# A change to a kernel

A Trainium2 kernel in raw Bass. Each change is traced through the code before it is run; then its result is given, and at the end why.

## The inputs

From the reference program:

~~~python
kernel_name = 'mk_seq_preln_d1_jaxref_r4_f6ece6'
~~~

The reference program's inputs, by name, type and shape:

~~~text
L0_attn_x: float32 [2, 2048, 256]
L0_attn_W1q: float32 [256, 256]
L0_attn_b1q: float32 [256]
L0_attn_W2q: float32 [256, 256]
L0_attn_b2q: float32 [256]
L0_attn_W1k: float32 [256, 256]
L0_attn_b1k: float32 [256]
L0_attn_W2k: float32 [256, 256]
L0_attn_b2k: float32 [256]
L0_attn_W1v: float32 [256, 256]
L0_attn_b1v: float32 [256]
L0_attn_W2v: float32 [256, 256]
L0_attn_b2v: float32 [256]
L0_attn_ln_w: float32 [256]
L0_attn_ln_b: float32 [256]
L0_ffn_tile_sigs: float32 [8, 32]
L0_ffn_W: float32 [8, 256, 256]
L0_ffn_b: float32 [8, 256]
~~~

## The kernel

This version passes the check below. Parts that the changes do not touch are left out, as marked.

~~~python
from contextlib import ExitStack
import concourse.bass as bass
from concourse import mybir
F32 = mybir.dt.float32
F32R = mybir.dt.float32r
I32 = mybir.dt.int32
ALU = mybir.AluOpType
ACT = mybir.ActivationFunctionType
AX_X = mybir.AxisListType.X
P = 128
NB = 2
T = 2048
C = 256
KC = C // P
GT = 512
CH = GT // P
PER = T // GT
STEPS = NB * PER
LAST = STEPS - 1
NT = 8
DP = 32
LOW = 32
EPS = 1e-5
# ... lines 24 to 34 stand in the diff
SPLITS = PER * CH - 1
ROUTED = 25
def mk_seq_kernel(nc, x, w1, w2, bias_cols, rows3, sigs2, ffn_w, ffn_b, pe, out):
    sorted_rows = nc.dram_tensor("sorted_rows", [SLOTS * P, ROW], F32, kind="Internal").ap()
    slot_rows = sorted_rows.rearrange("(n p) d -> n p d", p=P)
    x_gbp = x.rearrange("b (g c p) d -> b g p c d", p=P, c=CH)
    out_rows = out.rearrange("b s d -> (b s) d")
    with ExitStack() as ctx:
        def sb(name, shape, dt=F32):
            return ctx.enter_context(nc.sbuf_tensor(name, shape, dt))
        def ps(name):
            return ctx.enter_context(nc.psum_tensor(name, [P, 512], F32))
        def sem(name):
            return ctx.enter_context(nc.semaphore(name))
        w_stage = sb("w_stage", [P, 6, KC, C])
        w_sp = sb("w_sp", [P, 6, 2, KC, C], F32R)
        wf = sb("wf", [P, NT, 2, KC * C], F32R)
        b_cols = sb("b_cols", [P, 5, KC])
        b1c = b_cols[:, 0:3]
        b2c = b_cols[:, 3:5]
        row_stage = sb("row_stage", [P, 3, C])
        lnw_row, lnb_row, b2v_row = [row_stage[:, i] for i in range(3)]
        warm = sb("warm", [P, 1])
        ident = sb("ident", [P, P])
        tril = sb("tril", [P, P])
        half = sb("half", [P, CH])
        xt = [sb(f"xt{i}", [P, CH, C]) for i in range(2)]
        xres = [sb(f"xres{i}", [P, CH, ROW]) for i in range(2)]
# ... lines 63 to 70 left out
        k32 = sb("k32", [P, KC, GT])
        v32 = sb("v32", [P, CH, C])
        sc32 = sb("sc32", [P, GT])
        xnT = sb("xnT", [P, 2, KC, GT], F32R)
        qT = sb("qT", [P, 2, KC, GT], F32R)
        kT = sb("kT", [P, 2, KC, GT], F32R)
# ... lines 77 to 79 left out
        state = sb("state", [P, 2, KC * C], F32R)
        cen = sb("cen", [P, CH, C])
        st2 = sb("st2", [P, CH, 6])
        mv2 = sb("mv2", [P, CH, 2])
        ve2 = sb("ve2", [P, CH])
        rs2 = sb("rs2", [P, CH])
        st3 = sb("st3", [P, CH, 6])
        mv3 = sb("mv3", [P, CH, 2])
        ve3 = sb("ve3", [P, CH])
        nm3 = sb("nm3", [P, CH])
# ... lines 90 to 93 left out
        w_ps = ps("w_ps")
# ... lines 95 to 125 left out
        k_hi = sem("k_hi")
        k_lo = sem("k_lo")
# ... lines 128 to 143 left out
        var2 = sem("var2")
        rstd2 = sem("rstd2")
        x1_made = sem("x1_made")
        stat3 = sem("stat3")
        aggr3 = sem("aggr3")
        var3 = sem("var3")
        rstd3 = sem("rstd3")
        shift3 = sem("shift3")
        row_out = [sem(f"row_out{i}") for i in range(2)]
        sgn = sb("sgn", [2 * DP, 2, NT])
        sgn_r = sb("sgn_r", [2 * DP, NT], F32R)
        sig_in = sb("sig_in", [2 * DP, NT])
        bias_raw = [sb(f"bias_raw{i}", [LOW + 1, C]) for i in range(2)]
        bias_hl = sb("bias_hl", [P, NT * C], F32R)
        ones_r = sb("ones_r", [P, P], F32R)
        blank = sb("blank", [P, ROW])
# ... lines 160 to 162 left out
        def carve(*dims):
# ... lines 164 to 167 left out
            assert carved[0] <= 4 * KC * C
# ... lines 169 to 171 left out
        rsc = carve(NT, NJ)
        req = carve(NT, NJ)
        rcand = carve(NT, NJ)
        onehot = carve(NT, NJ)
        ranks = carve(2, NT, NJ)
        incl = carve(NT, NJ)
        before = carve(NT, NJ)
        place = carve(NT, NJ)
        slot_t = carve(NT, NJ)
        blk_gt = carve(NT, NJ)
        past = carve(NSLOT, NT)
# ... lines 183 to 187 left out
        revt = sb("revt", [P, NT, NJ])
        keep = sb("keep", [P, NT, NJ])
        blk_edge = sb("blk_edge", [P, NT, NJ])
        slot_no = sb("slot_no", [P, NSLOT, NT])
        keep8 = sb("keep8", [P, NT])
        sums8 = sb("sums8", [P, 3, NT])
        nblk, ends, starts = [sums8[:, i] for i in range(3)]
        tile_f = sb("tile_f", [P, NSLOT])
        tile_i = sb("tile_i", [1, NSLOT], I32)
# ... lines 197 to 202 left out
        H_ROWS = 6 * GT // ROW
        T_ROWS = 12 * GT // ROW
        ALL_ROWS = H_ROWS + T_ROWS
        REUSED = SLOTS - ALL_ROWS
        in_hT = sb("slot_rows", [P, T_ROWS, ROW])
        def row_buf(n):
            i = n % ALL_ROWS
            if i < H_ROWS:
                return in_h32[:, i * ROW:i * ROW + ROW]
# ... lines 212 to 218 left out
        def y_bank(n):
            return [ring[2], w_ps][n % 2] if n < NSLOT else [o_ps[0], ring[2], o_ps[1], w_ps][n % 4]
# ... lines 221 to 226 left out
        rv = sem("rv")
        rp = sem("rp")
        wf_t = sem("wf_t")
        wf_hi = sem("wf_hi")
        wf_lo = sem("wf_lo")
# ... lines 232 to 240 left out
        y_ps = sem("y_ps")
# ... lines 242 to 247 left out
        def cols(c):
            return slice(c * P, (c + 1) * P)
# ... lines 250 to 256 left out
        def _(sp):
# ... lines 258 to 278 left out
            for s in range(LAST):
# ... lines 280 to 283 left out
                if s + 2 < NT:
# ... lines 285 to 295 left out
            sp.wait_ge(fill, FILLS * LAST + 14)
            for n in range(H_ROWS, NSLOT):
# ... lines 298 to 300 left out
            for n in range(NSLOT, SLOTS):
# ... lines 302 to 305 left out
        def _(te):
            def mm3(o, lhs, rhs, start=True, stop=True, check=False):
                n = len(lhs)
                for k in range(n):
                    for i, (a, c) in enumerate(SPLIT):
                        last = te.matmul(o, lhs[k][a], rhs[k][c], start=start and k == 0 and i == 0,
                                         stop=stop and k == n - 1 and i == 2, skip_group_check=check)
                return last
            def wpair(m, k, n0, n1):
                return [w_sp[:, m, a, k, n0:n1] for a in range(2)]
            def front_transposes(s, first):
                te.wait_ge(xn_done, s + 1)
                for k in range(KC):
                    if not first:
                        te.wait_ge(v_sum if k else ktok_lo, 2 * s)
# ... lines 321 to 328 stand in the diff
                        te.wait_ge(w_lo, m // 2 + 1)
                    for k in range(KC):
                        if m == 0:
                            te.wait_ge(xnT_lo, 2 * s + 1 + k)
                        last = mm3(ring[(2 + m) % 3][:, :], [wpair(m // 2, k, m % 2 * P, m % 2 * P + P)],
                                   [[xnT[:, a, k, :] for a in range(2)]], start=k == 0, stop=k == KC - 1)
                    last.then_inc(fill, 1)
            def front_qk(s, which, first):
# ... lines 337 to 340 left out
                for j in (2 * which, 2 * which + 1):
# ... lines 342 to 345 left out
                    mm3(ring[(8 + j) % 3][:, :], [wpair(3 + which, k, j % 2 * P, j % 2 * P + P) for k in range(KC)],
                        [[hT[:, 2 * which + k, a, :] for a in range(2)] for k in range(KC)]).then_inc(fill, 1)
            def front_v(s, first):
# ... lines 349 to 352 left out
                for j in range(2):
# ... lines 354 to 357 left out
                    for c in (2 * j, 2 * j + 1):
                        last = mm3(ring[j][:, c % 2 * C:c % 2 * C + C],
                                   [[hT[:, 4 + k, a, cols(c)] for a in range(2)] for k in range(KC)],
                                   [wpair(5, k, 0, C) for k in range(KC)])
                    last.then_inc(fill, 1)
            def front_scores(s):
                te.wait_ge(q_lo, 2 * s + 2)
                te.wait_ge(k_lo, 2 * s + 2)
                if s:
                    te.wait_ge(sc_mask, s)
                for c in range(CH):
                    last = mm3(sc_ps[:, cols(c)], [[kT[:, a, k, cols(c)] for a in range(2)] for k in range(KC)],
                               [[qT[:, a, k, cols(c)] for a in range(2)] for k in range(KC)])
                last.then_inc(scores, 1)
            def front_ktok(s):
                for n in range(2):
# ... lines 374 to 377 left out
                    for i in range(4):
                        last = te.transpose(ring[(14 + n) % 3][:, cols(i)], k32[:, i % 2, cols(2 * n + i // 2)],
                                            ident[:, :])
                    last.then_inc(fill, 1)
            def back_chunk(s, c):
                i = CH * s + c
                if i >= 2:
                    te.wait_ge(o_cen, i - 1)
                o = o_ps[c % 2][:, 0:C]
                seen = has_state(s, c)
                if seen:
                    te.wait_ge(s_lo, splits_before(s, c))
                    mm3(o, [[qT[:, a, k, cols(c)] for a in range(2)] for k in range(KC)],
                        [[state[:, a, k * C:k * C + C] for a in range(2)] for k in range(KC)], stop=False)
                if c == 0:
                    te.wait_ge(v_lo, 2 * s + 2)
                    te.wait_ge(ktok_lo, 2 * s + 2)
                vs = [vtok[:, a, c, :] for a in range(2)]
                if not seen:
                    te.wait_ge(zeroed, s // PER + 1)
                if state_kept(s, c):
                    for k in range(KC):
                        last = mm3(s_ps[:, k * C:k * C + C], [[ktok[:, a, c, cols(k)] for a in range(2)]], [vs],
                                   start=False, check=True)
                    last.then_inc(s_ready, 1)
                if c == 0:
                    te.wait_ge(sc_lo, s + 1)
                mm3(o, [[scT[:, a, cols(c)] for a in range(2)]], [vs], start=not seen).then_inc(o_ready, 1)
            def tile_weights(t):
                te.wait_ge(tile_in[t % 2], 16 * (t // 2) + 16)
                if t:
                    te.wait_ge(wf_lo, t)
                for k in range(KC):
                    for o in range(KC):
                        last = te.transpose(w_ps[:, k * C + o * P:k * C + o * P + P],
                                            tile_stage[t % 2][:, o, cols(k)], ident[:, :])
                last.then_inc(wf_t, 1)
            def route_scores():
                te.wait_ge(rv, 3)
                te.wait_ge(table_in, 16)
                for j in range(NJ):
                    last = te.matmul(sc_ps[:, j * NT:j * NT + NT], peT[:, cols(j)], sgn_r[:, :],
                                     start=True, stop=True)
                last.then_inc(rp, 1)
            def route_counts():
                te.wait_ge(rv, 9)
# ... lines 424 to 438 left out
            te.wait_ge(rv, 10)
            front_scores(0)
            for s in range(LAST):
                front_transposes(s + 1, False)
                back_chunk(s, 0)
# ... lines 444 to 459 stand in the diff
                if n >= 3:
                    te.wait_ge(xb_lo, n - 2)
                elif n == 0:
                    te.wait_ge(ktok_lo, 2 * STEPS)
                elif n == 1:
                    te.wait_ge(v_sum, 2 * STEPS)
                else:
                    te.wait_ge(sc_mask, STEPS)
                for k in range(KC):
# ... lines 469 to 475 stand in the diff
                    te.wait_ge(y_done, y_before(n) + 1)
                te.matmul(y, ones_r[:, :], bias_hl[:, bass.ds(t * C, C)], start=True, stop=False)
                mm3(y, [[xb_all[:, n % XB, a, cols(k)] for a in range(2)] for k in range(KC)],
                    [[wf[:, bass.ds(t, 1), a, k * C:k * C + C].rearrange("p t c -> p (t c)") for a in range(2)]
                     for k in range(KC)], start=False).then_inc(y_ps, 1)
            def slots(ns):
                for n in ns:
                    if n + 2 < SLOTS:
                        slot_transposes(n + 2)
# ... lines 485 to 498 stand in the diff
        def _(act):
            act.dma_start(sig_in[:, :], sigs2).then_inc(sigs_in, 16)
            act.dma_start(b_cols[:, :, :].rearrange("p a k -> p (a k)"), bias_cols).then_inc(small_in, 16)
            act.dma_start(row_stage[:, :, :], rows3.partition_broadcast(P)).then_inc(small_in, 16)
            act.wait_ge(consts, 3)
            nc.scalar.activation(warm[:, :], half[:, 0:1], ACT.Gelu)
            def xnT_rounded(s):
                for k in range(KC):
                    act.wait_ge(fill, FILLS * s + 1 + k)
                    nc.scalar.copy(xnT[:, 0, k, :], ring[k][:, :]).then_inc(xnT_hi, 1)
            def hidden(s, m):
# ... lines 510 to 513 left out
                nc.scalar.copy(hT[:, m, 0, :], h32[:, m, :]).then_inc(h_hi, 1)
# ... lines 515 to 520 left out
            def k_rounded(s):
                for j in range(2):
                    act.wait_ge(fill, FILLS * s + 11 + j)
                    nc.scalar.activation(k32[:, j, :], ring[(10 + j) % 3][:, :], ACT.Identity,
                                         bias=b2c[:, K, j:j + 1]).then_inc(k_full, 1)
                    act.wait_ge(k_full, 2 * s + 1 + j)
                    nc.scalar.copy(kT[:, 0, j, :], k32[:, j, :]).then_inc(k_hi, 1)
            def v_rounded(s):
                for j in range(2):
                    act.wait_ge(v_sum, 2 * s + 1 + j)
                    nc.scalar.copy(vtok[:, 0, 2 * j:2 * j + 2, :], v32[:, 2 * j:2 * j + 2, :]).then_inc(v_hi, 1)
            def scores_rounded(s):
                act.wait_ge(sc_mask, s + 1)
                nc.scalar.copy(scT[:, 0, :], sc32[:, :]).then_inc(sc_hi, 1)
            def ktok_rounded(s):
                for n in range(2):
                    act.wait_ge(fill, FILLS * s + 15 + n)
                    nc.scalar.copy(ktok[:, 0, 2 * n:2 * n + 2, :],
                                   ring[(14 + n) % 3][:, :].rearrange("p (c d) -> p c d", c=2)
                                   ).then_inc(ktok_hi, 1)
            def state_rounded(s, c):
                if state_kept(s, c):
                    act.wait_ge(s_ready, splits_before(s, c) + 1)
                    nc.scalar.copy(state[:, 0, :], s_ps[:, :]).then_inc(s_hi, 1)
            def lead_norm(s, cs):
                if cs[0] == 0:
                    act.wait_ge(shift1, s + 1)
                    act.wait_ge(fill, FILLS * (s - 1) + 2)
                for c in cs:
                    last = nc.scalar.activation(xn[:, c, :], xt[s % 2][:, c, :], ACT.Identity, bias=sh1[:, c:c + 1],
                                                scale=rs1[:, c:c + 1])
                if cs[-1] == CH - 1:
                    last.then_inc(xn_done, 1)
            def tile_rounded(t):
                act.wait_ge(wf_t, t + 1)
                nc.scalar.copy(wf[:, t, 0, :], w_ps[:, :]).then_inc(wf_hi, 1)
                act.wait_ge(bias_set, 1)
                act.wait_ge(bias_in[t % 2], 16 * (t // 2) + 16)
                nc.scalar.copy(bias_hl[0:LOW + 1, t * C:t * C + C], bias_raw[t % 2][:, :]).then_inc(bias_hi, 1)
            for i in range(6):
                if i < 3:
                    act.wait_ge(w_in[i], 16)
                else:
                    act.wait_ge(w_scaled, 1)
                    act.wait_ge(w_in[i], 16)
                nc.scalar.copy(w_sp[:, i, 0, :, :], w_stage[:, i, :, :]).then_inc(w_hi, 1)
# ... lines 567 to 573 left out
            act.dma_start(sorted_rows.rearrange("(n p) d -> p n d", p=P),
                          blank[:, :].unsqueeze(1).broadcast_to([P, SLOTS, ROW])).then_inc(blank_in, 16)
# ... lines 576 to 580 left out
            def slot_norm(n):
# ... lines 582 to 584 left out
                else:
                    act.wait_ge(fill, FILLS * LAST + 2)
                r = row_buf(n)
                nc.scalar.activation(xn[:, n % CH, :], r[:, 0:C], ACT.Identity, bias=r[:, SHIFT:SHIFT + 1],
                                     scale=r[:, RSTD:RSTD + 1]).then_inc(xnb_done, 1)
            def slot_rounded(n):
                act.wait_ge(xb_t, n + 1)
                if n == 0:
                    act.wait_ge(fill, FILLS * LAST + 8)
                nc.scalar.copy(xb_all[:, n % XB, 0, :], t_bank(n)[:, 0:C]).then_inc(xb_hi, 1)
            for s in range(LAST):
                xnT_rounded(s + 1)
                state_rounded(s, 0)
                hidden(s + 1, 0)
                hidden(s + 1, 1)
                state_rounded(s, 1)
# ... lines 601 to 611 stand in the diff
                q_rounded(s + 1)
                k_rounded(s + 1)
# ... lines 614 to 620 stand in the diff
            def slots(ns):
                for n in ns:
                    if n + 3 < SLOTS:
                        slot_norm(n + 3)
                    if n + 2 < SLOTS:
                        slot_rounded(n + 2)
# ... lines 627 to 638 stand in the diff
                dve.wait_ge(x_in[s % 2], 16 * (s // 2 + 1))
                for c in range(CH):
                    nc.vector.bn_stats(st1[:, c, :], xt[s % 2][:, c, :]).then_inc(stat1, 1)
            def lead_var(s):
                dve.wait_ge(stat1, CH * s + CH)
                alone(dve, gate_dve)
                for c in range(CH):
                    last = nc.vector.bn_aggr(mv1[:, c, :], st1[:, c, :])
                last.then_inc(aggr1, 1)
# ... lines 648 to 650 left out
                nc.vector.tensor_scalar(nm1[:, :], mv1[:, :, 0], -1.0, None, ALU.mult)
                nc.vector.tensor_scalar(ve1[:, :], mv1[:, :, 1], EPS, None, ALU.add).then_inc(var1, 1)
            def lead_norm(s):
# ... lines 654 to 656 left out
                for c in range(CH):
                    last = nc.vector.tensor_scalar(xn[:, c, :], xt[s % 2][:, c, :], mv1[:, c, 0:1], rs1[:, c:c + 1],
                                                   ALU.subtract, ALU.mult)
                last.then_inc(xn_done, 1)
            def xnT_rest(s):
                for k in range(KC):
                    dve.wait_ge(xnT_hi, 2 * s + 1 + k)
                    nc.vector.tensor_tensor(xnT[:, 1, k, :], ring[k][:, :], xnT[:, 0, k, :].bitcast(F32),
                                            ALU.subtract).then_inc(xnT_lo, 1)
            def h_rest(s, m):
                dve.wait_ge(h_hi, 6 * s + m + 1)
                nc.vector.tensor_tensor(hT[:, m, 1, :], h32[:, m, :], hT[:, m, 0, :].bitcast(F32),
                                        ALU.subtract).then_inc(h_lo_dve, 1)
            def q_rest(s):
                for j in range(2):
                    dve.wait_ge(q_hi, 2 * s + 1 + j)
# ... lines 673 to 683 stand in the diff
                    nc.vector.tensor_tensor(ktok[:, 1, 2 * n:2 * n + 2, :],
                                            ring[(14 + n) % 3][:, :].rearrange("p (c d) -> p c d", c=2),
                                            ktok[:, 0, 2 * n:2 * n + 2, :].bitcast(F32),
                                            ALU.subtract).then_inc(ktok_lo, 1)
            def v_biased(s, j):
                dve.wait_ge(fill, FILLS * s + 13 + j)
                nc.vector.tensor_tensor(v32[:, 2 * j:2 * j + 2, :], ring[j][:, :].rearrange("p (c d) -> p c d", c=2),
                                        b2v_row[:, :].unsqueeze(1).broadcast_to([P, 2, C]),
                                        ALU.add).then_inc(v_sum, 1)
            def scores_masked(s):
                dve.wait_ge(scores, s + 1)
                nc.vector.tensor_tensor(sc32[:, :].rearrange("p (c i) -> p c i", c=CH),
                                        sc_ps[:, :].rearrange("p (c i) -> p c i", c=CH),
                                        tril[:, :].unsqueeze(1).broadcast_to([P, CH, P]), ALU.mult).then_inc(sc_mask, 1)
            def scores_rest(s):
                dve.wait_ge(sc_hi, s + 1)
                nc.vector.tensor_tensor(scT[:, 1, :], sc32[:, :], scT[:, 0, :].bitcast(F32),
                                        ALU.subtract).then_inc(sc_lo, 1)
            def state_cleared():
                nc.vector.memset(s_ps[:, :], 0.0).then_inc(zeroed, 1)
            def state_rest(s, c):
                if state_kept(s, c):
                    dve.wait_ge(s_hi, splits_before(s, c) + 1)
                    nc.vector.tensor_tensor(state[:, 1, :], s_ps[:, :], state[:, 0, :].bitcast(F32),
                                            ALU.subtract).then_inc(s_lo, 1)
                    if s == PER - 1 and c == CH - 2:
                        dve.wait_ge(s_lo, SPLITS)
                        state_cleared()
            def out_centred(s, c):
                i = CH * s + c
                o = o_ps[c % 2][:, 0:C]
                dve.wait_ge(o_ready, i + 1)
                nc.vector.bn_stats(st2[:, c, :], o).then_inc(o_stat, 1)
                dve.wait_ge(o_stat, i + 1)
                alone(dve, gate_dve)
                nc.vector.bn_aggr(mv2[:, c, :], st2[:, c, :]).then_inc(o_aggr, 1)
# ... lines 720 to 750 stand in the diff
                                        ALU.subtract).then_inc(wf_lo, 1)
                dve.wait_ge(bias_hi, t + 1)
                nc.vector.tensor_tensor(bias_hl[LOW:LOW + 1, t * C:t * C + C], bias_raw[t % 2][LOW:LOW + 1, :],
                                        bias_hl[LOW:LOW + 1, t * C:t * C + C].bitcast(F32),
                                        ALU.subtract).then_inc(bias_lo, 1)
            done = [0]
            def link(ins):
                done[0] += 1
                ins.then_inc(rv, 1)
                dve.wait_ge(rv, done[0])
            def over_t(a):
                return a.unsqueeze(1).broadcast_to([P, NT, NJ])
            def over_j(a):
                return a.unsqueeze(2).broadcast_to([P, NT, NJ])
            def by_j(a):
                return a.rearrange("p t j -> p j t")
            def route_signs():
# ... lines 768 to 770 left out
                link(nc.vector.tensor_tensor(sgn_r[:, :], sgn[:, 0, :], sgn[:, 1, :], ALU.subtract))
            def route_argmax():
                dve.wait_ge(rp, 1)
                dve.wait_ge(rconst, 7)
                link(nc.vector.tensor_copy(rsc[:, :, :], sc_ps[:, 0:NJ * NT].rearrange("p (j t) -> p t j", t=NT)))
                link(nc.vector.tensor_reduce(rmax[:, :], by_j(rsc[:, :, :]), AX_X, ALU.max))
                link(nc.vector.tensor_tensor(req[:, :, :], rsc[:, :, :], over_t(rmax[:, :]), ALU.is_ge))
                link(nc.vector.tensor_tensor(rcand[:, :, :], req[:, :, :], revt[:, :, :], ALU.mult))
# ... lines 779 to 783 left out
            def route_blocks():
                link(nc.vector.tensor_tensor_scan(incl[:, :, :].rearrange("p t j -> p (t j)"),
                                                  keep[:, :, :].rearrange("p t j -> p (t j)"),
                                                  ranks[:, 1].rearrange("p t j -> p (t j)"), 0.0,
                                                  ALU.mult, ALU.add))
                link(nc.vector.tensor_tensor(blk_gt[:, :, :], over_j(incl[:, :, NJ - 1]), blk_edge[:, :, :],
                                             ALU.is_gt))
                link(nc.vector.tensor_reduce(nblk, blk_gt[:, :, :], AX_X, ALU.add))
                link(nc.vector.tensor_tensor_scan(ends, keep8[:, :], nblk, 0.0, ALU.mult, ALU.add))
                link(nc.vector.tensor_tensor(starts, ends, nblk, ALU.subtract))
            def route_slots():
                link(nc.vector.tensor_tensor(before[:, :, :], incl[:, :, :], ranks[:, 1], ALU.subtract))
                link(nc.vector.tensor_tensor(before[:, :, :], before[:, :, :], ranks[:, 0], ALU.add))
                link(nc.vector.scalar_tensor_tensor(out=place[:, :, :], in0=over_j(starts), scalar=float(P),
                                                    in1=before[:, :, :], op0=ALU.mult, op1=ALU.add))
                link(nc.vector.tensor_tensor(slot_t[:, :, :], place[:, :, :], onehot[:, :, :], ALU.mult))
                link(nc.vector.tensor_reduce(slot[:, :], by_j(slot_t[:, :, :]), AX_X, ALU.add))
            def route_tables():
                link(nc.vector.tensor_copy(slot_i[:, 0], slot[:, :]))
                link(nc.vector.tensor_scalar(slot_i[:, 1], slot[:, :], float(NSLOT * P), None, ALU.add))
                link(nc.vector.tensor_tensor(past[:, :, :], slot_no[:, :, :],
                                             ends.unsqueeze(1).broadcast_to([P, NSLOT, NT]), ALU.is_ge))
                link(nc.vector.tensor_reduce(tile_f[:, :], past[:, :, :], AX_X, ALU.add))
                link(nc.vector.tensor_scalar(tile_i[:, :], tile_f[0:1, :], float(NT - 1), None, ALU.min))
# ... lines 808 to 812 left out
            def weights_rest(ws):
                for i in ws:
                    dve.wait_ge(w_hi, i + 1)
                    nc.vector.tensor_tensor(w_sp[:, i, 1, :, :], w_stage[:, i, :, :],
                                            w_sp[:, i, 0, :, :].bitcast(F32), ALU.subtract).then_inc(w_lo, 1)
# ... lines 818 to 821 left out
            nc.vector.tensor_scalar(w_stage[:, 3, :, :], w_stage[:, 3, :, :], INV_SCALE, None,
                                    ALU.mult).then_inc(w_scaled, 1)
            weights_rest((3, 4, 5))
            dve.wait_ge(small_in, 32)
            nc.vector.tensor_scalar(b2c[:, Q, :], b2c[:, Q, :], INV_SCALE, None, ALU.mult).then_inc(w_scaled, 1)
            lead_stat(1)
            lead_var(1)
            h_rest(0, 0)
            route_argmax()
            for m in (2, 4):
                h_rest(0, m)
            route_ranks()
# ... lines 834 to 840 stand in the diff
            dve.wait_ge(consts, 4)
            scores_masked(0)
            scores_rest(0)
            xnT_rest(1)
            state_rest(0, 0)
            out_centred(0, 0)
            def slot_rest(n):
                dve.wait_ge(xb_hi, n + 1)
                nc.vector.tensor_tensor(xb_all[:, n % XB, 1, :], t_bank(n)[:, 0:C],
                                        xb_all[:, n % XB, 0, :].bitcast(F32), ALU.subtract).then_inc(xb_lo, 1)
            def slot_out(n):
                dve.wait_ge(y_ps, n + 1)
                r = row_buf(n)[:, 0:C]
                nc.vector.tensor_tensor(r, y_bank(n)[:, 0:C], r, ALU.add).then_inc(y_done, 1)
            def slots(ns):
                for n in ns:
                    if n + 2 < SLOTS:
                        slot_rest(n + 2)
                    slot_out(n)
            for s in range(LAST):
                state_rest(s, 1)
                out_centred(s, 1)
                if s == 0:
                    route_blocks()
                if s + 2 < STEPS:
                    lead_stat(s + 2)
                    lead_var(s + 2)
# ... lines 868 to 924 stand in the diff
            nc.gpsimd.memset(ident[:, :], 0.0).then_inc(consts, 1)
            pool.wait_ge(consts, 1)
            nc.gpsimd.affine_select(out=ident[:, :], in_=ident[:, :], compare_op=ALU.not_equal, fill=1.0, base=0,
                                    pattern=[[-1, P]], channel_multiplier=1).then_inc(consts, 1)
            nc.gpsimd.memset(half[:, :], -0.5).then_inc(consts, 1)
            nc.gpsimd.memset(tril[:, :], 1.0).then_inc(rconst, 1)
            pool.wait_ge(rconst, 1)
            exact = dict(allow_small_or_imprecise_dtypes=True)
            def rstd_lead(s):
                pool.wait_ge(var1, s + 1)
                nc.gpsimd.tensor_tensor(rs1[:, :], ve1[:, :], half[:, :], ALU.pow).then_inc(rstd1, 1)
                pool.wait_ge(rstd1, s + 1)
                nc.gpsimd.tensor_tensor(sh1[:, :], nm1[:, :], rs1[:, :], ALU.mult).then_inc(shift1, 1)
            def residual(s):
# ... lines 939 to 941 left out
                nc.gpsimd.iota(xres[s % 2][:, :, PLACE].bitcast(I32), [[P, CH]], base=s * GT, channel_multiplier=1)
                nc.gpsimd.tensor_tensor(xres[s % 2][:, :, 0:C], xt[s % 2][:, :, :],
                                        lnb_row[:, :].unsqueeze(1).broadcast_to([P, CH, C]),
                                        ALU.add).then_inc(res_done, 1)
            def h_rest(s, m):
                pool.wait_ge(h_hi, 6 * s + m + 1)
                nc.gpsimd.tensor_tensor(hT[:, m, 1, :], h32[:, m, :], hT[:, m, 0, :].bitcast(F32),
                                        ALU.subtract).then_inc(h_lo_pool, 1)
            def v_rest(s):
                for j in range(2):
                    pool.wait_ge(v_hi, 2 * s + 1 + j)
# ... lines 953 to 970 stand in the diff
                                            in_=xres[s % 2][:, c, :], in_offset=None).then_inc(row_out[s % 2], 16)
            pool.wait_ge(consts, 3)
            rstd_lead(0)
            nc.gpsimd.affine_select(out=tril[:, :], in_=tril[:, :], compare_op=ALU.is_ge, fill=0.0, base=0,
                                    pattern=[[1, P]], channel_multiplier=-1).then_inc(consts, 1)
# ... lines 976 to 981 left out
                                    pattern=[[1, P]], channel_multiplier=-1).then_inc(rconst, 1)
            nc.gpsimd.iota(revt[:, :, :], [[-1, NT], [0, NJ]], base=NT, channel_multiplier=0, **exact)
            nc.gpsimd.iota(blk_edge[:, :, :], [[0, NT], [P, NJ]], base=0, channel_multiplier=0, **exact
                           ).then_inc(rconst, 1)
            nc.gpsimd.iota(slot_no[:, :, :], [[1, NSLOT], [0, NT]], base=0, channel_multiplier=0, **exact
# ... lines 987 to 992 stand in the diff
            rstd_lead(1)
            for m in (1, 3, 5):
                h_rest(0, m)
            v_rest(0)
            nc.gpsimd.memset(bias_hl[:, :].bitcast(F32), 0.0).then_inc(bias_set, 1)
# ... lines 998 to 1003 left out
            for s in range(LAST):
                if s == 1:
                    pool.wait_ge(blank_in, 16)
                    pool.wait_ge(rv, ROUTED)
                if s:
                    rstd_x1(s - 1)
                    rows_sorted(s - 1, (0, 1))
# ... lines 1011 to 1013 left out
                if s:
                    rows_sorted(s - 1, (2, 3))
                h_rest(s + 1, 3)
                h_rest(s + 1, 5)
                rstd_out(s)
                residual(s + 1)
                v_rest(s + 1)
            def slots(ns):
                for n in ns:
                    pool.wait_ge(y_done, n + 1)
                    pool.indirect_dma_start(out=out_rows,
                                            out_offset=bass.IndirectOffsetOnAxis(
# ... lines 1026 to 1044 stand in the diff
    import math
    import numpy as np
    pos = np.arange(seq, dtype=np.float32)[:, None]
    step = np.arange(0, dim, 2, dtype=np.float32) * np.float32(-math.log(10000.0) / dim)
    angle = (pos * np.exp(step.astype(np.float64)).astype(np.float32)).astype(np.float64)
    table = np.zeros((seq, dim), dtype=np.float32)
# ... lines 1051 to 1058 left out
def kernel(**inputs):
# ... lines 1060 to 1065 left out
    col = lambda name: x[name].reshape(KC, P).T
# ... lines 1067 to 1084 left out
~~~

## The check

Each version is built for the chip and then run in the instruction-level simulator with its race detector on. The run must end, and the outputs must be finite and agree with the reference within bounds. A version can fail by a data race, a semaphore race, a deadlock, NaN or inf, wrong values, a read of memory that it has not written, or a refusal by the build. The simulator fills memory that was never written with NaN and refuses most reads of bytes that still belong to an earlier tile.

## Change 1, to the kernel above

~~~diff
--- before.py
+++ after.py
@@ -24,11 +24,12 @@
 INV_SCALE = float((C * 512) ** -0.5)
 NJ = T // P
 SHIFT, RSTD, PLACE = C, C + 1, C + 2
-ROW = C + 3
+ROW = C + 4
 NSLOT = NJ + NT - 1
 SLOTS = NB * NSLOT
 NOWHERE = 2 * NB * T
 FILLS = 16
+KEPT = 10
 WARM = 24
 SPLIT = ((0, 0), (0, 1), (1, 0))
 Q, K, V = range(3)
@@ -321,8 +322,17 @@
                     for c in range(CH):
                         last = te.transpose(ring[k][:, cols(c)], xn[:, c, cols(k)], ident[:, :])
                     last.then_inc(fill, 1)
+            tiles = []
+            def tile_number():
+                n = len(tiles)
+                if n < KEPT:
+                    if n == 0:
+                        te.wait_ge(rv, ROUTED)
+                    tiles.append(te.value_load(tile_i[0:1, n:n + 1], min_val=0, max_val=NT - 1))
             def front_h(s, ms, first):
                 for m in ms:
+                    if 3 <= s < 7:
+                        tile_number()
                     if m >= 3:
                         te.wait_ge(gelu, 6 * s + m - 2)
                     if first and m % 2 == 0:
@@ -444,16 +454,16 @@
                 front_h(s + 1, (0, 1), False)
                 back_chunk(s, 1)
                 front_h(s + 1, (2, 3), False)
-                tile_weights(s)
+                tile_weights(s + 1 if s else 0)
                 back_chunk(s, 2)
                 front_h(s + 1, (4, 5), False)
+                if s == 0:
+                    tile_weights(1)
                 back_chunk(s, 3)
                 front_qk(s + 1, 0, False)
                 front_qk(s + 1, 1, False)
                 front_v(s + 1, False)
                 front_ktok(s + 1)
-                if s + 1 == LAST:
-                    tile_weights(NT - 1)
                 front_scores(s + 1)
             def slot_transposes(n):
                 te.wait_ge(xnb_done, n + 1)
@@ -469,7 +479,10 @@
                     last = te.transpose(t_bank(n)[:, cols(k)], xn[:, n % CH, cols(k)], ident[:, :])
                 last.then_inc(xb_t, 1)
             def slot_products(n):
-                t = te.value_load(tile_i[0:1, n % NSLOT:n % NSLOT + 1], min_val=0, max_val=NT - 1)
+                if n % NSLOT < KEPT:
+                    t = tiles[n % NSLOT]
+                else:
+                    t = te.value_load(tile_i[0:1, n % NSLOT:n % NSLOT + 1], min_val=0, max_val=NT - 1)
                 y = y_bank(n)[:, 0:C]
                 te.wait_ge(xb_lo, n + 1)
                 if y_before(n) is not None:
@@ -485,14 +498,12 @@
                     slot_products(n)
             slot_transposes(0)
             slot_transposes(1)
-            back_chunk(LAST, 0)
-            te.wait_ge(rv, ROUTED)
             te.wait_ge(wf_lo, NT)
             te.wait_ge(bias_lo, NT)
-            for c in range(1, CH):
-                slots((2 * c - 2, 2 * c - 1))
+            for c in range(CH):
+                slots((2 * c, 2 * c + 1))
                 back_chunk(LAST, c)
-            slots(range(2 * CH - 2, NSLOT))
+            slots(range(2 * CH, NSLOT))
             te.wait_ge(o_cen, CH * STEPS)
             slots(range(NSLOT, SLOTS))
         @block.scalar
@@ -601,11 +612,13 @@
                 hidden(s + 1, 2)
                 hidden(s + 1, 3)
                 state_rounded(s, 2)
-                tile_rounded(s)
+                tile_rounded(s + 1 if s else 0)
                 if s + 2 < STEPS:
                     lead_norm(s + 2, (0, 1))
                 hidden(s + 1, 4)
                 hidden(s + 1, 5)
+                if s == 0:
+                    tile_rounded(1)
                 if s + 2 < STEPS:
                     lead_norm(s + 2, (2, 3))
                 state_rounded(s, 3)
@@ -614,7 +627,6 @@
                 v_rounded(s + 1)
                 ktok_rounded(s + 1)
                 if s + 1 == LAST:
-                    tile_rounded(NT - 1)
                     slot_norm(0)
                     slot_norm(1)
                 scores_rounded(s + 1)
@@ -627,12 +639,10 @@
             slot_norm(2)
             slot_rounded(0)
             slot_rounded(1)
-            state_rounded(LAST, 0)
-            slots((0, 1))
-            state_rounded(LAST, 1)
-            slots((2, 3))
-            state_rounded(LAST, 2)
-            slots(range(4, SLOTS))
+            for c in range(CH):
+                slots((2 * c, 2 * c + 1))
+                state_rounded(LAST, c)
+            slots(range(2 * CH, SLOTS))
         @block.vector
         def _(dve):
             def lead_stat(s):
@@ -673,11 +683,10 @@
                     nc.vector.scalar_tensor_tensor(out=qT[:, 1, j, :], in0=ring[(8 + j) % 3][:, :],
                                                    scalar=b2c[:, Q, j:j + 1], in1=qT[:, 0, j, :].bitcast(F32),
                                                    op0=ALU.add, op1=ALU.subtract).then_inc(q_lo, 1)
-            def k_rest(s):
-                for j in range(2):
-                    dve.wait_ge(k_hi, 2 * s + 1 + j)
-                    nc.vector.tensor_tensor(kT[:, 1, j, :], k32[:, j, :], kT[:, 0, j, :].bitcast(F32),
-                                            ALU.subtract).then_inc(k_lo, 1)
+            def k_rest(s, j):
+                dve.wait_ge(k_hi, 2 * s + 1 + j)
+                nc.vector.tensor_tensor(kT[:, 1, j, :], k32[:, j, :], kT[:, 0, j, :].bitcast(F32),
+                                        ALU.subtract).then_inc(k_lo, 1)
             def ktok_rest(s):
                 for n in range(2):
                     dve.wait_ge(ktok_hi, 2 * s + 1 + n)
@@ -720,31 +729,31 @@
                 dve.wait_ge(o_aggr, i + 1)
                 nc.vector.scalar_tensor_tensor(out=cen[:, c, :], in0=o, scalar=mv2[:, c, 0:1], in1=lnw_row[:, :],
                                                op0=ALU.subtract, op1=ALU.mult).then_inc(o_cen, 1)
-            def out_var(cs=slice(0, CH)):
-                nc.vector.tensor_scalar(ve2[:, cs], mv2[:, cs, 1], EPS, None, ALU.add).then_inc(var2, 1)
-            def x1_final(s, cs, part=0):
-                if cs[0] == 0 or part:
-                    dve.wait_ge(rstd2, s + 1 + part)
+            def out_var():
+                nc.vector.tensor_scalar(ve2[:, :], mv2[:, :, 1], EPS, None, ALU.add).then_inc(var2, 1)
+            def x1_final(s, cs):
+                if cs[0] == 0:
+                    dve.wait_ge(rstd2, s + 1)
                     dve.wait_ge(res_done, s + 1)
                 for c in cs:
                     nc.vector.scalar_tensor_tensor(out=xres[s % 2][:, c, 0:C], in0=cen[:, c, :],
                                                    scalar=rs2[:, c:c + 1], in1=xres[s % 2][:, c, 0:C],
                                                    op0=ALU.mult, op1=ALU.add).then_inc(x1_made, 1)
-            def x1_stats(s, cs=range(CH)):
+            def x1_stats(s, cs):
                 dve.wait_ge(x1_made, CH * s + cs[-1] + 1)
                 for c in cs:
                     last = nc.vector.bn_stats(st3[:, c, :], xres[s % 2][:, c, 0:C])
-                last.then_inc(stat3, 1)
-            def x1_var(s, cs=range(CH), part=0):
-                dve.wait_ge(stat3, s + 1 + part)
+                if cs[-1] == CH - 1:
+                    last.then_inc(stat3, 1)
+            def x1_var(s):
+                dve.wait_ge(stat3, s + 1)
                 alone(dve, gate_dve)
-                for c in cs:
+                for c in range(CH):
                     last = nc.vector.bn_aggr(mv3[:, c, :], st3[:, c, :])
                 last.then_inc(aggr3, 1)
-                dve.wait_ge(aggr3, s + 1 + part)
-                cs = slice(cs[0], cs[-1] + 1)
-                nc.vector.tensor_scalar(nm3[:, cs], mv3[:, cs, 0], -1.0, None, ALU.mult)
-                nc.vector.tensor_scalar(ve3[:, cs], mv3[:, cs, 1], EPS, None, ALU.add).then_inc(var3, 1)
+                dve.wait_ge(aggr3, s + 1)
+                nc.vector.tensor_scalar(nm3[:, :], mv3[:, :, 0], -1.0, None, ALU.mult)
+                nc.vector.tensor_scalar(ve3[:, :], mv3[:, :, 1], EPS, None, ALU.add).then_inc(var3, 1)
             def tile_rest(t):
                 dve.wait_ge(wf_hi, t + 1)
                 nc.vector.tensor_tensor(wf[:, t, 1, :], w_ps[:, :], wf[:, t, 0, :].bitcast(F32),
@@ -834,7 +843,8 @@
             dve.wait_ge(w_scaled, 2)
             q_rest(0)
             lead_norm(1)
-            k_rest(0)
+            k_rest(0, 0)
+            k_rest(0, 1)
             v_biased(0, 0)
             v_biased(0, 1)
             ktok_rest(0)
@@ -868,57 +878,56 @@
                 h_rest(s + 1, 0)
                 state_rest(s, 2)
                 out_centred(s, 2)
-                tile_rest(s)
+                tile_rest(s + 1 if s else 0)
                 if s == 0:
                     route_slots()
                 h_rest(s + 1, 2)
                 out_centred(s, 3)
                 out_var()
+                if s == 0:
+                    tile_rest(1)
                 h_rest(s + 1, 4)
                 q_rest(s + 1)
                 state_rest(s, 3)
                 x1_final(s, (0, 1))
-                k_rest(s + 1)
+                k_rest(s + 1, 0)
+                x1_final(s, (2,))
+                k_rest(s + 1, 1)
                 v_biased(s + 1, 0)
                 v_biased(s + 1, 1)
+                x1_final(s, (3,))
                 if s == 0:
                     route_tables()
+                x1_stats(s, (0, 1))
                 ktok_rest(s + 1)
                 if s + 1 == LAST:
-                    tile_rest(NT - 1)
+                    slot_rest(0)
                 scores_masked(s + 1)
-                x1_final(s, (2,))
+                x1_stats(s, (2, 3))
                 scores_rest(s + 1)
                 if s + 1 == LAST:
-                    slot_rest(0)
                     slot_rest(1)
+                    x1_var(s)
                 else:
                     xnT_rest(s + 2)
-                state_rest(s + 1, 0)
-                out_centred(s + 1, 0)
-                x1_final(s, (3,))
-                x1_stats(s)
-                x1_var(s)
-            part = (range(CH - 1), (CH - 1,))
-            slots((0, 1))
-            state_rest(LAST, 1)
-            out_centred(LAST, 1)
-            slots((2, 3))
-            state_rest(LAST, 2)
-            out_centred(LAST, 2)
-            out_var(slice(0, CH - 1))
-            slots((4,))
-            x1_final(LAST, part[0])
-            x1_stats(LAST, part[0])
-            x1_var(LAST, part[0])
-            slots((5,))
-            out_centred(LAST, CH - 1)
-            out_var(slice(CH - 1, CH))
-            slots((6,))
-            x1_final(LAST, part[1], 1)
-            x1_stats(LAST, part[1])
-            x1_var(LAST, part[1], 1)
-            slots(range(7, SLOTS))
+                    state_rest(s + 1, 0)
+                    out_centred(s + 1, 0)
+                    x1_var(s)
+            for c in range(CH):
+                slots((2 * c, 2 * c + 1))
+                state_rest(LAST, c)
+                out_centred(LAST, c)
+            out_var()
+            slots((8, 9))
+            x1_final(LAST, (0, 1))
+            slots((10,))
+            x1_final(LAST, (2, 3))
+            slots((11,))
+            x1_stats(LAST, (0, 1))
+            slots((12,))
+            x1_stats(LAST, (2, 3))
+            x1_var(LAST)
+            slots(range(13, SLOTS))
         @block.gpsimd
         def _(pool):
             pool.dma_start(peT, pe).then_inc(table_in, 16)
@@ -953,18 +962,17 @@
                     nc.gpsimd.tensor_tensor(vtok[:, 1, 2 * j:2 * j + 2, :], v32[:, 2 * j:2 * j + 2, :],
                                             vtok[:, 0, 2 * j:2 * j + 2, :].bitcast(F32),
                                             ALU.subtract).then_inc(v_lo, 1)
-            def rstd_out(s, cs=slice(0, CH), part=0):
-                pool.wait_ge(var2, s + 1 + part)
-                nc.gpsimd.tensor_tensor(rs2[:, cs], ve2[:, cs], half[:, cs], ALU.pow).then_inc(rstd2, 1)
-            def rstd_x1(s, cs=slice(0, CH), part=0):
-                pool.wait_ge(var3, s + 1 + part)
-                nc.gpsimd.tensor_tensor(xres[s % 2][:, cs, RSTD], ve3[:, cs], half[:, cs], ALU.pow
-                                        ).then_inc(rstd3, 1)
-                pool.wait_ge(rstd3, s + 1 + part)
-                nc.gpsimd.tensor_tensor(xres[s % 2][:, cs, SHIFT], nm3[:, cs], xres[s % 2][:, cs, RSTD], ALU.mult
+            def rstd_out(s):
+                pool.wait_ge(var2, s + 1)
+                nc.gpsimd.tensor_tensor(rs2[:, :], ve2[:, :], half[:, :], ALU.pow).then_inc(rstd2, 1)
+            def rstd_x1(s):
+                pool.wait_ge(var3, s + 1)
+                nc.gpsimd.tensor_tensor(xres[s % 2][:, :, RSTD], ve3[:, :], half[:, :], ALU.pow).then_inc(rstd3, 1)
+                pool.wait_ge(rstd3, s + 1)
+                nc.gpsimd.tensor_tensor(xres[s % 2][:, :, SHIFT], nm3[:, :], xres[s % 2][:, :, RSTD], ALU.mult
                                         ).then_inc(shift3, 1)
-            def rows_sorted(s, cs, part=0):
-                pool.wait_ge(shift3, s + 1 + part)
+            def rows_sorted(s, cs):
+                pool.wait_ge(shift3, s + 1)
                 for c in cs:
                     at = slot_i[:, s // PER, CH * (s % PER) + c:CH * (s % PER) + c + 1]
                     pool.indirect_dma_start(out=sorted_rows, out_offset=bass.IndirectOffsetOnAxis(ap=at, axis=0),
@@ -987,6 +995,8 @@
                            ).then_inc(rconst, 1)
             pool.wait_ge(small_in, 32)
             residual(0)
+            for i in range(2):
+                nc.gpsimd.memset(xres[i][:, :, PLACE:ROW], 0.0)
             nc.gpsimd.memset(blank[:, :], 0.0).then_inc(blank_set, 1)
             pool.wait_ge(blank_set, 1)
             nc.gpsimd.memset(blank[:, PLACE:PLACE + 1].bitcast(I32), NOWHERE).then_inc(blank_set, 1)
@@ -1026,19 +1036,14 @@
                                                 ap=row_buf(n)[:, PLACE:PLACE + 1].bitcast(I32), axis=0),
                                             in_=row_buf(n)[:, 0:C], in_offset=None,
                                             bounds_check=NB * T - 1, oob_is_err=False).then_inc(sent[n >= REUSED], 16)
-            part = (slice(0, CH - 1), slice(CH - 1, CH))
             rstd_x1(LAST - 1)
             rows_sorted(LAST - 1, range(CH))
-            slots((0, 1))
-            rstd_out(LAST, part[0])
-            slots((2, 3))
-            rstd_x1(LAST, part[0])
-            rows_sorted(LAST, range(CH - 1))
-            rstd_out(LAST, part[1], 1)
-            slots((4, 5))
-            rstd_x1(LAST, part[1], 1)
-            rows_sorted(LAST, (CH - 1,), 1)
-            slots(range(6, SLOTS))
+            slots(range(6))
+            rstd_out(LAST)
+            slots((6, 7))
+            rstd_x1(LAST)
+            rows_sorted(LAST, range(CH))
+            slots(range(8, SLOTS))
             pool.wait_ge(sent[0], 16 * REUSED)
             pool.wait_ge(sent[1], 16 * (SLOTS - REUSED))
 def position_table(seq, dim):
~~~

### Trace

1. The hunks, in order.
- Constants: `ROW` goes from 259 to 260 and `KEPT = 10` is new. This touches `xres`, `blank`, `sorted_rows` and the row buffers.
- PE `tile_number`: loads up to ten entries of `tile_i` into values during `front_h` for s = 3 to 6, after `rv`.
- PE loop: `tile_weights` is renumbered (`tile_stage`, `w_ps`, `wf_t`, `wf_lo`).
- PE `slot_products`: takes kept values where `n % NSLOT < KEPT`.
- PE tail: slots come before each `back_chunk(LAST, c)`.
- ACT: `tile_rounded` is renumbered. `tile_rounded(NT - 1)` leaves the end of the loop, and the tail is reordered.
- DVE helpers: `k_rest` is split by j, the part arguments go, and `stat3` is raised only by the last chunk.
- DVE loop: `x1_final` and `x1_stats` are spread out, and `slot_rest(0)` moves ahead of `scores_masked(s + 1)`. The DVE tail is reordered.
- Pool: part arguments go, a memset of `xres[i][:, :, PLACE:ROW]` is added after `residual(0)`, and the tail is reordered.

2. Row sizes. `H_ROWS` = 3072 // 260 = 11, as 3072 // 259 = 11. `T_ROWS` = 6144 // 260 = 23, as before. `ALL_ROWS` stays 34, `SLOTS` 46 and `REUSED` 12. Growth per partition is 92 bytes in `slot_rows`, 32 in the two `xres` and 4 in `blank`. The row-slot mapping is unchanged.

3. Kept tile numbers. The loop reaches `front_h(s + 1, ...)` for 1 to 7, so s = 3 to 6 offers 24 calls and ten take effect. The first waits `te.wait_ge(rv, ROUTED)`. Is `tile_i` written by then? `route_tables()` runs on DVE in trip s = 0, and PE asks in trip 2. Entries 0 to 9 lie inside the 23 columns of `tile_i`. Later direct loads come after the same wait. This closes, as far as the data goes; whether ten values held in PE registers fit cannot be formed from the printed lines.

4. Tile weights. Trip 0 calls `tile_weights(0)` and then `tile_weights(1)`; trips 1 to 6 call 2 to 7, so all eight are done. Can trip 0 stall? `tile_weights(1)` waits `wf_lo` >= 1. DVE runs `tile_rest(0)` before `out_centred(0, 3)`, so PE passes and goes on to `back_chunk(0, 3)`. ACT runs `tile_rounded(1)` after `hidden(1, 5)`, whose `fill` increments come from `front_h(1, (4, 5))`, ahead of `tile_weights(1)` on PE. DVE's `tile_rest(1)` follows `out_centred(0, 3)`. No cycle here.

5. The split of `k_rest` and the x1 work. `k_lo` still rises by two per step. `x1_final(s, (0, 1))` waits `rstd2` and `res_done`; chunks 2 and 3 come later on the same queue. `x1_stats(s, (0, 1))` waits `x1_made` >= 4s + 2 and `x1_stats(s, (2, 3))` waits 4s + 4. `stat3` rises once per step and `x1_var` waits s + 1. These counts agree.

6. The moved `slot_rest(0)` on DVE, in the last trip, s = 6. The queue now reads `ktok_rest(7)`, `slot_rest(0)`, `scores_masked(7)`. `slot_rest(0)` begins with `dve.wait_ge(xb_hi, n + 1)`, which is `xb_hi` >= 1. Who raises `xb_hi`? The printed increment is in ACT's `slot_rounded`, `.then_inc(xb_hi, 1)`. Can ACT reach `slot_rounded(0)` while DVE stands here?

7. ACT in the same trip: `ktok_rounded(7)`, `slot_norm(0)`, `slot_norm(1)`, `scores_rounded(7)`. After the loop come `slot_norm(2)`, `slot_rounded(0)`, `slot_rounded(1)`. So `scores_rounded(7)` stands ahead of `slot_rounded(0)` on ACT. It begins with `act.wait_ge(sc_mask, s + 1)`, which is `sc_mask` >= 8.

8. The value of `sc_mask`. The increment is in DVE's `scores_masked`. One call runs before the loop for step 0, and trips 0 to 5 call steps 1 to 6, giving 7. The eighth is `scores_masked(7)`, which DVE issues only after `slot_rest(0)`. So DVE waits for `xb_hi` = 1 from ACT, behind ACT's wait for `sc_mask` = 8, which DVE has not reached.

9. Is there another way out? `slot_rounded` is called at n = 0 and 1 after the loop and inside ACT's `slots` at n + 2, all behind `scores_rounded(7)`. PE can issue `slot_transposes(0)` and raise `xb_t`, but that does not move ACT past its wait. The Trainium skill describes ScalarE and VectorE as strict FIFO, so neither passes the blocked instruction. In the removed order `scores_masked` and `scores_rest` stood before `slot_rest(0)`, so `sc_mask` reached 8 first. The cycle is therefore new, and timing does not alter it.

10. The Pool memset. `residual(0)` runs `iota` into `xres[0][:, :, PLACE]`; the new loop then writes 0.0 to `PLACE:ROW` of both buffers. For i = 0 this erases the places of step 0, so its 512 rows would all carry index 0 into the output scatter. `residual(1)`, run later, rewrites `xres[1]`, and `residual(2)` rewrites `xres[0]` only for step 2. This is a second fault, of wrong output.

11. Are those two Pool writes a data race as well? No wait stands between the `iota` and the memset, while the two overlapping `blank` memsets are separated by `pool.wait_ge(blank_set, 1)`. In the Trainium skill's account each Q7 core starts the next instruction when it finishes its own share, and both writes of a partition belong to one core. So the writes are ordered on the chip, though a detector that asks for a semaphore could report them. That makes a race possible but not certain.

12. The other tail changes. PE's `slots((0, 1))` before `back_chunk(LAST, 0)` pairs with DVE's `slots((0, 1))`, `state_rest(LAST, 0)`, `out_centred(LAST, 0)` and with ACT's loop over c. Pool's `slots(range(6))` before `rstd_out(LAST)` needs `y_done` 6, which DVE gives before `out_var()`. No cycle shows here.

13. Weighing. The ACT–DVE cycle of steps 6 to 9 holds on every schedule and stops the run before any output row is scattered, so the wrong places of step 10 never show. The unwaited Pool overwrite comes earlier in time, but it is a race only under a stricter view than the chip's. The forecast is a hang in the last trip, with DVE at `xb_hi` >= 1 and ACT at `sc_mask` >= 8.

Verdict before the run: it deadlocks (chance of passing: 2 in 100).

### Result

The version failed with a data race.

~~~text
RaceCondition: Single-core race (core 0)
WRITE(xres0) without proper synchronization with prior op WRITE(xres0) which is Pool instruction #22, but this WRITE is only synchronized with Pool instructions through #16.
Prior Instruction I-5988 :  PL Iota wait:S[x_in0]>=16 out=[dt.int32@xres0_set+258:[[1040, 128], [260, 4]]] pattern=[[128, 4]] base=0 channel_multiplier=1 
Current Instruction I-5990 :  PL Memset out=[dt.float32@xres0_set+258:[[1040, 128], [260, 4], [1, 2]]] mode=Const constant=0 
~~~

## Trying a fix

Step 11, with step 10: the memset of `PLACE:ROW` (#current, `xres0_set+258`, `[1, 2]`) overwrites Pool #22, the iota at +258, synchronized only through #16. Only column 259 lacks a writer; `PLACE + 1:ROW` suffices. Steps 6 to 9's cycle also holds: `slot_rest(0)` belongs behind `scores_rest`.

~~~diff
--- before.py
+++ after.py
@@ -901,10 +901,9 @@
                 x1_stats(s, (0, 1))
                 ktok_rest(s + 1)
-                if s + 1 == LAST:
-                    slot_rest(0)
                 scores_masked(s + 1)
                 x1_stats(s, (2, 3))
                 scores_rest(s + 1)
                 if s + 1 == LAST:
+                    slot_rest(0)
                     slot_rest(1)
                     x1_var(s)
@@ -997,5 +996,5 @@
             residual(0)
             for i in range(2):
-                nc.gpsimd.memset(xres[i][:, :, PLACE:ROW], 0.0)
+                nc.gpsimd.memset(xres[i][:, :, PLACE + 1:ROW], 0.0)
             nc.gpsimd.memset(blank[:, :], 0.0).then_inc(blank_set, 1)
             pool.wait_ge(blank_set, 1)
~~~

The memset now writes only the padding column, which no `iota` touches, so the race and the lost places both go; the scatters still find all 260 columns written. `scores_masked(7)` now raises `sc_mask` to 8 before DVE waits for `xb_hi`, so ACT can reach `slot_rounded(0)`. Counts and space stay as they were. The left-out SP waits and overlays in the reordered tail remain the main risk; a pass is likelier than not. Chance of passing: 80 in 100.

The patched version passed the check.

The run confirms that the patched version, not run on a chip, has neither a reported race nor a hang. Both faults are cured and no wait is added. It gives up one part of the change: `slot_rest(0)` no longer runs ahead of `scores_masked(7)`. By the printed waits, a place directly behind `scores_masked(7)` would break the cycle too, so the try's "belongs behind `scores_rest`" asks for more than is needed; that place was not run. Moving `slot_rounded(0)` ahead of `scores_rounded(7)` on ACT might have kept that, untested. No run tested either move alone, so the wait cycle rests on the code.

## Why change 1 failed

The check does not take order on the Pool queue as synchronization between two writes of the same bytes; that rule comes from the message. Before the change `PLACE` was the last column of a row and no memset of `xres` was printed, so the `iota` had no such partner. The second rule: on two engines that keep queue order, two waits are never met when the count of each comes only from behind the other wait on the other engine's queue.

A chip would be harmed, though not by the pair's order: both instructions span the same partitions, so each core does its own share of both in turn. In that order the memset erases the place indices of step 0, so its rows would scatter to output row 0 if the run got that far. The DVE–ACT wait cycle would hang a chip before any output row is scattered. Neither was run.

The trace in hindsight. Step 13 went wrong. It ranked the hang first, although it granted that the Pool overwrite "comes earlier in time", and it set the race aside as one "only under a stricter view than the chip's". The check applies that stricter view. Step 11 had the exact pair, and had even noted the printed counterpart, the two `blank` memsets with a wait between them, but left the race "possible but not certain". The `ident` and `tril` code also waits on its own semaphore before rewriting. The pair stands in the Pool setup, before the `for s in range(LAST)` loop, and the cycle in trip s = 6, so the race is met first.

Steps 6 to 9 hold by the printed lines, but the failing run stopped too early to show the cycle. The patched version ran to its end with that order removed, and its memset spares the places of step 10.

To carry over. When a write is added on Pool, compare its bytes with every earlier Pool write of the same buffer that no wait separates from it. This checker reports an overlap of two Pool writes that only queue order separates, and a setup-time race is met before a hang in the last trip.
